# A change to a kernel

A Trainium2 kernel in Tile for eight cores. Each change is traced through the code before it is run; then its result is given, and at the end why.

## The inputs

From the reference program:

~~~python
kernel_name = 'mk_seq_postln_d1_jaxref_r4_b7ea01'
~~~

The reference program's inputs, by name, type and shape, before any split over the cores:

~~~text
L0_attn_x: bfloat16 [8, 1024, 256]
L0_attn_W_qkv: bfloat16 [16, 256, 48]
L0_attn_W_out: bfloat16 [16, 16, 256]
L0_ffn_mix_kernel: bfloat16 [3, 256]
L0_ffn_W1: bfloat16 [9, 256, 64]
L0_ffn_b1: bfloat16 [9, 64]
L0_ffn_W2: bfloat16 [9, 64, 256]
L0_ffn_b2: bfloat16 [9, 256]
L0_ffn_Wo1: bfloat16 [256, 64]
L0_ffn_bo1: bfloat16 [64]
L0_ffn_Wo2: bfloat16 [64, 9]
L0_ffn_bo2: bfloat16 [9]
L0_ffn_gamma: bfloat16 [256]
L0_ffn_beta: bfloat16 [256]
~~~

## The kernel

This version passes the check below.

~~~python
from contextlib import ExitStack
from concourse import mybir
F = mybir.dt.float32
BF = mybir.dt.bfloat16
FR = mybir.dt.float32r
I32 = mybir.dt.int32
AF = mybir.ActivationFunctionType
ALU = mybir.AluOpType
AX = mybir.AxisListType
ET = mybir.EngineType
S, D, NH, H, NP, DM = 1024, 256, 16, 16, 9, 64
CHUNKS = [(0, 25, [0, 1, 2]), (25, 24, [3, 4, 5]), (49, 15, [6, 7])]
LNBLK = [100, 128, 120]
EPS = 1e-5
NEG = -1e30
SAFE = 240.0
def input_shard_spec():
    return {"L0_attn_x": (("core_a", "core_b", "hbm"), None, None)}
def units_of_head():
    return [(kb, q) for kb in range(8) for q in range(2 * kb, 16)]
def runs_of(units):
    runs = []
    for i, (kb, q) in enumerate(units):
        if runs and runs[-1][1] == kb:
            runs[-1][3] += 1
        else:
            runs.append([i, kb, q, 1])
    return runs
def kernel(tc, ins, outs):
    nc = tc.nc
    with (
        tc.sbuf_pool(name="const", bufs=1) as cp,
        tc.sbuf_pool(name="work", bufs=2) as wp,
        tc.sbuf_pool(name="work4", bufs=4) as wq,
        tc.sbuf_pool(name="prob", bufs=5) as pp,
        ExitStack() as main,
    ):
        body(tc, nc, ins, outs[0], cp, wp, wq, pp, main)
def body(tc, nc, ins, out, cp, wp, wq, pp, main):
    x = ins["L0_attn_x"]
    mm = nc.tensor.matmul
    dve, pool, act = nc.vector, nc.gpsimd, nc.scalar
    ps = {}
    def misc(shape, dt=F):
        return ps["m"].tile(shape, dt, name="misc", tag="misc")
    x_sb = cp.tile([128, 8, D], BF, name="x_sb")
    xr = x[0].rearrange("(t p) d -> p t d", p=128)
    wraw = cp.tile([128, 2, 16, 48], BF, name="wraw")
    Wq = ins["L0_attn_W_qkv"]
    for i in range(2):
        nc.sync.dma_start(out=x_sb[:, 4 * i:4 * i + 4, :], in_=xr[:, 4 * i:4 * i + 4, :])
    for n0, n1 in ((0, 2), (2, 8)):
        for v in range(2):
            for dc in range(2):
                a, e = 8 * v + n0, 8 * v + n1
                nc.sync.dma_start(out=wraw[:, dc, a:e], in_=Wq[a:e, dc * 128:(dc + 1) * 128, :].rearrange("n p c -> p n c"))
    ld = nc.sync.dma_start
    w1b = cp.tile([128, 2, NP, DM], BF, name="w1b")
    wo1b = cp.tile([128, 2, DM], BF, name="wo1b")
    for v in range(2):
        ld(out=w1b[:, v], in_=ins["L0_ffn_W1"][:, v * 128:(v + 1) * 128, :].rearrange("n p m -> p n m"))
    ld(out=wo1b[:], in_=ins["L0_ffn_Wo1"].rearrange("(v p) m -> p v m", p=128))
    wo_sb = cp.tile([128, 2, D], BF, name="wo_sb")
    ld(out=wo_sb[:], in_=ins["L0_attn_W_out"].rearrange("n h d -> (n h) d").rearrange("(c p) d -> p c d", p=128))
    mkT = cp.tile([128, 2, 3], BF, name="mkT")
    for v in range(2):
        ld(out=mkT[:, v, :], in_=ins["L0_ffn_mix_kernel"][:, v * 128:(v + 1) * 128].rearrange("t p -> p t"))
    w2 = cp.tile([128, 5, D], BF, name="w2")
    w2f = ins["L0_ffn_W2"].rearrange("n m d -> (n m) d")
    ld(out=w2[:, 0:4, :], in_=w2f[0:512, :].rearrange("(i p) d -> p i d", p=128))
    ld(out=w2[0:64, 4, :], in_=w2f[512:576, :])
    ld(out=w2[64:73, 4, :], in_=ins["L0_ffn_b2"][:, :])
    b1b = cp.tile([128, 5], BF, name="b1b")
    b1f = ins["L0_ffn_b1"][:, :].flatten()
    ld(out=b1b[:, 0:4], in_=b1f[0:512].rearrange("(i p) -> p i", p=128))
    ld(out=b1b[0:64, 4:5], in_=b1f[512:576].unsqueeze(1))
    bo1b = cp.tile([64, 1], BF, name="bo1b")
    ld(out=bo1b[:], in_=ins["L0_ffn_bo1"][:].unsqueeze(1))
    wo2b = cp.tile([64, NP], BF, name="wo2b")
    ld(out=wo2b[:], in_=ins["L0_ffn_Wo2"][:, :])
    bo2b = cp.tile([1, NP], BF, name="bo2b")
    ld(out=bo2b[:], in_=ins["L0_ffn_bo2"][:].unsqueeze(0))
    gam = cp.tile([128, D], BF, name="gam")
    ld(out=gam[:], in_=ins["L0_ffn_gamma"][:].partition_broadcast(128))
    bet = cp.tile([1, D], BF, name="bet")
    ld(out=bet[:], in_=ins["L0_ffn_beta"][:].unsqueeze(0))
    warm = cp.tile([128, 512], BF, name="warm")
    dve.memset(warm[:], 0.0)
    idf = cp.tile([128, 128], F, name="idf")
    pool.memset(idf[:], 1.0)
    pool.affine_select(idf[:], idf[:], pattern=[[-1, 128]], compare_op=ALU.is_equal, fill=0.0, base=0, channel_multiplier=1)
    idb = cp.tile([128, 128], BF, name="idb")
    pool.memset(idb[:], 1.0)
    pool.affine_select(idb[:], idb[:], pattern=[[-1, 128]], compare_op=ALU.is_equal, fill=0.0, base=0, channel_multiplier=1)
    tiny = cp.tile([1, 2], F, name="tiny")
    act.activation(tiny[:], warm[0:1, 0:2], AF.Exp)
    head = tc.psum_pool(name="ps_head", bufs=6, reuse_waits="tile")
    ps["m"] = head.__enter__()
    warmp = tc.psum_pool(name="ps_warm", bufs=1, reuse_waits="tile")
    warmp_pool = warmp.__enter__()
    pw0 = warmp_pool.tile([128, 512], F, name="warmps")
    def keep_warm(n):
        for _ in range(n):
            mm(pw0[:], lhsT=warm[:, 0:128], rhs=warm[:], start=True, stop=True)
    keep_warm(4)
    idf4 = idf.rearrange("p (j c) -> p j c", c=32)
    mq = cp.tile([128, 1], F, name="mq")
    dve.tensor_reduce(mq[:], idf4[:, :, 0:16], axis=AX.XY, op=ALU.add)
    kone = cp.tile([128, 1], F, name="kone")
    dve.tensor_reduce(kone[:], idf4[:, :, 16:18], axis=AX.XY, op=ALU.add)
    blk = cp.tile([128, 4], BF, name="blk")
    with nc.allow_low_precision("sums of zeros and one 1"):
        dve.tensor_reduce(blk[:], idf4[:, :, :], axis=AX.X, op=ALU.add)
    negm = cp.tile([128, 128], BF, name="negm")
    pool.memset(negm[:], 0.0)
    pool.affine_select(negm[:], negm[:], pattern=[[-1, 128]], compare_op=ALU.is_ge, fill=NEG, base=0, channel_multiplier=1)
    e64 = cp.tile([128, 2, 32], BF, name="e64")
    with nc.allow_low_precision("sums of zeros and one 1"):
        dve.tensor_tensor(e64.rearrange("p h c -> p (h c)"), idb[:, 0:64], idb[:, 64:128], op=ALU.add)
    vs = cp.tile([128, 8, 16, 32], BF, name="vs")
    pool.memset(vs[:, :, :, 16:32].bitcast(F), 0.0)
    pool.memset(vs[:, :, :, 16:17], 1.0)
    sel = cp.tile([128, 2, 17], BF, name="sel")
    pool.memset(sel[:], 0.0)
    for j in range(4):
        pool.tensor_copy(sel[32 * j:32 * j + 17, j % 2, :], idb[32 * j:32 * j + 17, 32 * j:32 * j + 17])
    mdc = [cp.tile([128, 128], BF, name=f"mdc{i}") for i in range(len(CHUNKS))]
    def mask_step(ci):
        q0, w, _ = CHUNKS[ci]
        gx = wp.tile([128, 2, 2, 32], BF, name="gx", tag="gx")
        dve.memset(gx[:], 0.0)
        for h in range(2):
            dve.tensor_copy(gx[:, :, h, 0:w], idb[:, 64 * h + q0:64 * h + q0 + w].unsqueeze(1).to_broadcast([128, 2, w]))
        pm = misc([128, 128])
        mm(pm[:], lhsT=gx.rearrange("p u h c -> p (u h c)"), rhs=negm[:], start=True, stop=True)
        dve.tensor_copy(mdc[ci][:], pm[:])
    xT = cp.tile([128, 2, S], BF, name="xT")
    for hf in range(2):
        for v in range(2):
            pt = misc([128, 512], BF)
            for t in range(4):
                nc.tensor.transpose(pt[:, t * 128:(t + 1) * 128], x_sb[:, 4 * hf + t, v * 128:(v + 1) * 128], idb[:])
            (dve.tensor_copy, act.copy)[v](xT[:, v, hf * 512:(hf + 1) * 512], pt[:])
        keep_warm(2)
    wqk = cp.tile([128, 2, 4, 2, 4, 32], BF, name="wqk")
    def prep_w(eng, g):
        for c in range(2):
            for u in range(2):
                eng.tensor_copy(
                    wqk[:, :, g, c, 2 * u:2 * u + 2, :],
                    wraw.rearrange("p d (v g u) c -> p d g u v c", v=2, u=2)[:, :, g, u, :, 16 * c:16 * c + 32],
                )
    prep_w(dve, 0)
    qT = [cp.tile([128, S], BF, name=f"qT{g}") for g in range(4)]
    kT = [cp.tile([128, S], BF, name=f"kT{g}") for g in range(4)]
    qz = [[cp.tile([128, S], BF, name=f"qz{g}_{v}") for v in range(2)] for g in range(4)]
    mv2 = cp.tile([128, 2], F, name="mv2")
    for v in range(2):
        dve.tensor_reduce(mv2[:, v:v + 1], idf.rearrange("p (u v c) -> p v u c", v=2, c=32)[:, v], axis=AX.XY, op=ALU.add)
    def split_q(eng, g, h):
        for v in range(2):
            eng.tensor_scalar(qz[g][v][:, h], qT[g][:, h], mv2[:, v:v + 1], None, op0=ALU.mult)
    sq = [cp.tile([128, 2, S], BF, name=f"sq{i}") for i in range(2)]
    def proj(g, c, hf, p):
        for v in range(2):
            mm(p, lhsT=wqk[:, v, g, c].rearrange("p j c -> p (j c)"), rhs=xT[:, v, hf * 512:(hf + 1) * 512], start=(v == 0), stop=(v == 1))
    def evac_qk(g, c, hf, p):
        o = (qT, kT)[c][g][:, hf * 512:(hf + 1) * 512]
        if c == 0:
            act.activation(o, p, AF.Identity, scale=mq[:, 0:1])
        else:
            dve.tensor_scalar(o, p, mq[:, 0:1], kone[:, 0:1], op0=ALU.mult, op1=ALU.add)
    def norms(nrm, i0, i1, g):
        for i in range(i0, i1):
            mm(nrm[:, i, :], lhsT=sq[g % 2][:, i // 8, (i % 8) * 128:(i % 8 + 1) * 128], rhs=blk[:], start=True, stop=True)
    def square(g, hf):
        h = slice(hf * 512, (hf + 1) * 512)
        dve.tensor_tensor(sq[g % 2][:, 0, h], qT[g][:, h], qT[g][:, h], op=ALU.mult)
        dve.tensor_tensor(sq[g % 2][:, 1, h], kT[g][:, h], kT[g][:, h], op=ALU.mult)
    m1 = cp.tile([128, 4], F, name="m1")
    flags = [cp.tile([1, 1], I32, name=f"flag{i}") for i in range(2)]
    def set_max(g, nrm):
        dve.tensor_reduce(m1[:, g:g + 1], nrm.rearrange("p i j -> p (i j)"), axis=AX.X, op=ALU.max)
    def set_flag(i):
        pf = misc([2, 128])
        mm(pf[:], lhsT=m1[:, 2 * i:2 * i + 2], rhs=idf[:], start=True, stop=True)
        pf2 = wp.tile([2, 1], F, name="pf2", tag="pf2")
        dve.tensor_reduce(pf2[:], pf[:], axis=AX.X, op=ALU.max)
        pg = misc([1, 2])
        mm(pg[:], lhsT=pf2[:], rhs=idf[0:2, 0:2], start=True, stop=True)
        m2 = wp.tile([1, 1], F, name="m2", tag="m2")
        dve.tensor_reduce(m2[:], pg[:], axis=AX.X, op=ALU.max)
        dve.tensor_scalar(flags[i][:], m2[:], SAFE, None, op0=ALU.is_gt)
    def guard(i):
        rv = nc.values_load(flags[i][0:1, 0:1], engines={ET.PE, ET.DVE}, min_val=0, max_val=1,
                            skip_runtime_bounds_check_because="the result of a comparison, compared with 1 and not used as an address")
        with tc.If(rv == 1):
            for g in (2 * i, 2 * i + 1):
                mx = wp.tile([128, 8, 4], F, name="gmx", tag="gmx")
                mt = wp.tile([128, 1], F, name="gmt", tag="gmt")
                for j in range(4):
                    for qb in range(8):
                        n = 128 * qb + 128
                        for c in range(0, n, 512):
                            e = min(n, c + 512)
                            ps = misc([128, 512])
                            mm(ps[:, 0:e - c], lhsT=qT[g][32 * j:32 * j + 16, qb * 128:(qb + 1) * 128], rhs=kT[g][32 * j:32 * j + 16, c:e],
                               start=True, stop=True, tile_position=(32 * j, 0))
                            if e == n:
                                dve.tensor_tensor(ps[:, n - 128 - c:n - c], ps[:, n - 128 - c:n - c], negm[:], op=ALU.add)
                            dve.tensor_reduce(mx[:, qb, j:j + 1] if c == 0 else mt[:], ps[:, 0:e - c], axis=AX.X, op=ALU.max)
                            if c:
                                dve.tensor_tensor(mx[:, qb, j:j + 1], mx[:, qb, j:j + 1], mt[:], op=ALU.max)
                rr = wp.tile([128, 8, 4, 32], BF, name="grr", tag="grr")
                dve.memset(rr[:], 0.0)
                dve.tensor_scalar(rr[:, :, :, 16], mx[:], -1.0, None, op0=ALU.mult)
                dve.scalar_tensor_tensor(rr[:, :, :, 17], mx[:], -1.0, rr[:, :, :, 16], op0=ALU.mult, op1=ALU.subtract)
                for qb in range(8):
                    pt = misc([128, 128], BF)
                    nc.tensor.transpose(pt[:], rr[:, qb].rearrange("p j c -> p (j c)"), idb[:])
                    dve.tensor_tensor(qT[g][:, qb * 128:(qb + 1) * 128], qT[g][:, qb * 128:(qb + 1) * 128], pt[:], op=ALU.add)
                split_q(dve, g, slice(0, S))
    def proj_v(tt):
        p = misc([128, 2, 256])
        vps.append(p)
        for i in range(2):
            t = 2 * tt + i
            for v in range(2):
                mm(p[:, i, :], lhsT=xT[:, v, t * 128:(t + 1) * 128], rhs=wraw[:, v, :, 32:48], start=(v == 0), stop=(v == 1))
    def evac_v(t):
        (act.copy, dve.tensor_copy)[t // 2 % 2](
            vs[:, t, :, 0:16].rearrange("p (g u v) h -> p v (g u) h", u=2, v=2),
            vps[t // 2][:, t % 2].rearrange("p (v a h) -> p v a h", v=2, h=16),
        )
    vps = []
    prep_w(dve, 1)
    prep_w(pool, 2)
    prep_w(pool, 3)
    for g in range(2):
        for hf in range(2):
            h = slice(hf * 512, (hf + 1) * 512)
            for c in range(2):
                p = misc([128, 512])
                proj(g, c, hf, p[:])
                act.activation((qT, kT)[c][g][:, h], p[:], AF.Identity, scale=mq[:, 0:1], **(dict(bias=kone[:, 0:1]) if c else {}))
            square(g, hf)
            split_q(dve, g, h)
    nrm = warmp_pool.tile([128, 2, 16, 4], F, name="nrm")
    proj_v(0)
    norms(nrm[:, 0], 0, 16, 0)
    mask_step(0)
    proj_v(1)
    keep_warm(3)
    norms(nrm[:, 1], 0, 16, 1)
    dve.tensor_reduce(m1[:, 0:2], nrm.rearrange("p g i j -> p g (i j)"), axis=AX.X, op=ALU.max)
    proj_v(2)
    keep_warm(2)
    set_flag(0)
    for t in (0, 1, 2, 3):
        evac_v(t)
    proj_v(3)
    for t in (4, 5, 6, 7):
        evac_v(t)
    keep_warm(4)
    warmp.__exit__(None, None, None)
    head.__exit__(None, None, None)
    for k, nb in (("s", 2), ("b", 1), ("m", 3)):
        ps[k] = main.enter_context(tc.psum_pool(name=f"ps_{k}", bufs=nb, reuse_waits="tile"))
    guard(0)
    w1 = cp.tile([128, 2, NP * DM], FR, name="w1")
    pool.tensor_copy(w1[:], w1b.rearrange("p v n m -> p v (n m)"))
    wo1 = cp.tile([128, 2, DM], FR, name="wo1")
    pool.tensor_copy(wo1[:], wo1b[:])
    idr = cp.tile([128, 128], FR, name="idr")
    pool.tensor_copy(idr[:], idf[:])
    dg = cp.tile([128, 2, 3, 128], FR, name="dg")
    mkf = cp.tile([128, 2, 3], F, name="mkf")
    pool.tensor_copy(mkf[:], mkT[:])
    for v in range(2):
        for t in range(3):
            pool.tensor_scalar(dg[:, v, t, :], idf[:], mkf[:, v, t:t + 1], None, op0=ALU.mult)
    onesb = cp.tile([128, 2], BF, name="onesb")
    pool.memset(onesb[:], 1.0)
    oner = cp.tile([1, 128], BF, name="oner")
    pool.memset(oner[:], 1.0)
    onesf = cp.tile([1, 128], F, name="onesf")
    pool.memset(onesf[:], 1.0)
    half = cp.tile([128, 4], F, name="half")
    pool.memset(half[:], -0.5)
    cmean = cp.tile([128, 2], F, name="cmean")
    pool.memset(cmean[:], 1.0 / D)
    cmr = cp.tile([128, 2], FR, name="cmr")
    pool.tensor_copy(cmr[:], cmean[:])
    rank = cp.tile([128, 1, NP], F, name="rank")
    for i in range(NP):
        pool.memset(rank[:, 0, i:i + 1], float(NP - i))
    bo1 = cp.tile([64, 1], F, name="bo1")
    pool.tensor_copy(bo1[:], bo1b[:])
    wo2 = cp.tile([64, NP], F, name="wo2")
    pool.tensor_copy(wo2[:], wo2b[:])
    bo2 = cp.tile([1, NP], F, name="bo2")
    pool.tensor_copy(bo2[:], bo2b[:])
    x1 = cp.tile([128, 2, S + 2], FR, name="x1")
    zero2 = cp.tile([128, 2, 1], F, name="zero2")
    pool.memset(zero2[:], 0.0)
    pool.tensor_copy(x1[:, :, 0:1], zero2[:])
    pool.tensor_copy(x1[:, :, S + 1:S + 2], zero2[:])
    wmax = max(c[1] for c in CHUNKS)
    b2s = []
    for i in range(2):
        b2 = cp.tile([128, 4, wmax, 2, 16], BF, name=f"b2_{i}")
        pool.memset(b2.rearrange("p g q u a -> p (g q u a)").bitcast(F), 0.0)
        b2s.append(b2)
    hms = []
    for i in range(3):
        hm = cp.tile([128, 640], BF, name=f"hm{i}")
        pool.memset(hm[:, 576:640], 0.0)
        hms.append(hm)
    wsum = cp.tile([128, 2], F, name="wsum")
    b1f32 = cp.tile([128, 5], F, name="b1f32")
    pool.memset(b1f32[:], 0.0)
    pool.tensor_copy(b1f32[:, 0:4], b1b[:, 0:4])
    pool.tensor_copy(b1f32[0:64, 4:5], b1b[0:64, 4:5])
    b1s = cp.tile([128, 5, 16], BF, name="b1s")
    pool.memset(b1s[:], 0.0)
    for i in range(5):
        for k in range(2 if i < 4 else 1):
            pool.tensor_copy(b1s[64 * k:64 * k + 64, i, 2 * i + k:2 * i + k + 1], b1f32[64 * k:64 * k + 64, i:i + 1])
    UN = units_of_head()
    stream = []
    for ci, (q0, w, _) in enumerate(CHUNKS):
        cap = 512 // w // 2 * 2
        nt = -(-len(UN) // cap)
        U = -(-len(UN) // nt)
        U += U % 2
        tl = [UN[i:i + U] for i in range(0, len(UN), U)]
        for g in range(4):
            for i, units in enumerate(tl):
                for v in range(2):
                    stream.append(dict(ci=ci, g=g, v=v, units=units, runs=runs_of(units), first=(i == 0), last=(i == len(tl) - 1)))
    def emit_s(i):
        t = stream[i]
        q0, w, _ = CHUNKS[t["ci"]]
        g, v = t["g"], t["v"]
        s = ps["s"].tile([128, 2, 512], F, name="s", tag="s")
        first = True
        for pos, kb, qh, cnt in t["runs"]:
            for u in range(2):
                rows = slice(64 * u, 64 * u + 64)
                if qh == 2 * kb:
                    assert cnt >= 2
                    mm(
                        s[:, u, pos * w:(pos + 2) * w].rearrange("p (h c) -> p h c", c=w),
                        lhsT=mdc[t["ci"]][rows, :], rhs=e64[rows, :, 0:w],
                        start=first, stop=False, tile_position=(64 * u, 0), skip_group_check=True,
                    )
            for u in range(2):
                rows = slice(64 * u, 64 * u + 64)
                mm(
                    s[:, u, pos * w:(pos + cnt) * w],
                    lhsT=kT[g][rows, kb * 128:(kb + 1) * 128],
                    rhs=qz[g][v][rows, :].rearrange("p (a b) -> p a b", b=64)[:, qh:qh + cnt, q0:q0 + w],
                    start=(first and qh != 2 * kb), stop=True, tile_position=(64 * u, 0), skip_group_check=True,
                )
            first = False
        t["s"] = s
    def emit_e(i):
        t = stream[i]
        n = len(t["units"]) * CHUNKS[t["ci"]][1]
        p = pp.tile([128, 2, 512], BF, name="p", tag="p")
        act.activation(p[:, :, 0:n], t["s"][:, :, 0:n], AF.Exp, scale=0.25)
        t["p"] = p
    cur = {}
    def emit_av(i):
        a, b_ = stream[i], stream[i + 1]
        ci, g = a["ci"], a["g"]
        q0, w, _ = CHUNKS[ci]
        if a["first"]:
            cur["b"] = ps["b"].tile([128, 512], F, name="b", tag="b")
        b = cur["b"]
        runs = a["runs"]
        mms = [(vs, kb, qh, pos, cnt) for pos, kb, qh, cnt in runs]
        for r, (vt, kb, qh, pos, cnt) in enumerate(mms):
            for t in (a, b_):
                for u in range(2):
                    j = 2 * u + t["v"]
                    mm(
                        b[32 * j:32 * j + 32, qh * w:(qh + cnt) * w],
                        lhsT=vt[:, kb, 4 * g + j, :],
                        rhs=t["p"][:, u, pos * w:(pos + cnt) * w],
                        start=(a["first"] and r == 0), stop=(a["last"] and r == len(mms) - 1),
                        tile_position=(0, 32 * j), skip_group_check=True,
                    )
        cur["open"] = (b, 16 * w) if not a["last"] else None
        if a["last"]:
            b2 = b2s[ci % 2]
            view = b[:, 0:16 * w].rearrange("p (a b) -> p b a", b=w)
            if ci == len(CHUNKS) - 1:
                dve.tensor_copy(b2[0:64, g, 0:w, 0, :], view[0:64])
                dve.tensor_copy(b2[64:128, g, 0:w, 1, :], view[64:128])
            else:
                bb = wp.tile([128, wmax, 16], BF, name="bb", tag="bb")
                dve.tensor_copy(bb[:, 0:w, :], view)
                for u in range(2):
                    pool.tensor_copy(b2[64 * u:64 * u + 64, g, 0:w, u, :], bb[64 * u:64 * u + 64, 0:w, :])
    def post_steps(ci):
        q0, w, _ = CHUNKS[ci]
        n = 16 * w
        tok0 = 16 * q0
        b2 = b2s[ci % 2]
        L = LNBLK[ci]
        T = n // L
        st = {}
        def c_step(a, e):
            if a == 0:
                st["y"] = wp.tile([128, 2, n], FR, name="y", tag="y")
                st["yt"] = wp.tile([128, 2, n], F, name="yt", tag="yt")
            c = misc([128, e - a, 2, 17])
            for q in range(a, e):
                for g in range(4):
                    mm(c[32 * g:32 * g + 32, q - a], lhsT=b2[:, g, q].rearrange("p u a -> p (u a)"), rhs=sel[:], start=True, stop=True, tile_position=(0, 32 * g))
            r = wp.tile([128, 13, 2], F, name="r", tag="r")
            dve.reciprocal(r[:, 0:e - a, :], c[:, :, :, 16])
            dve.tensor_tensor(r[:, 0:e - a, :], r[:, 0:e - a, :], wsum[:].unsqueeze(1).to_broadcast([128, e - a, 2]), op=ALU.mult)
            dve.tensor_tensor(
                st["yt"][:, :, a * 16:e * 16].rearrange("p v (q h) -> p q v h", h=16),
                c[:, :, :, 0:16], r[:, 0:e - a, :].unsqueeze(3).to_broadcast([128, e - a, 2, 16]), op=ALU.mult)
        def y_step():
            y, yt = st["y"], st["yt"]
            ysq = wp.tile([128, 2, n], FR, name="ysq", tag="ysq")
            dve.tensor_tensor(y[:], yt[:], xT[:, :, tok0:tok0 + n], op=ALU.add)
            if over:
                act.activation(ysq[:], y[:], AF.Square)
            else:
                pool.tensor_tensor(ysq[:, 0], y[:, 0], y[:, 0], op=ALU.mult)
                dve.tensor_tensor(ysq[:, 1], y[:, 1], y[:, 1], op=ALU.mult)
            st["ysq"] = ysq
        def stat_step():
            ps = misc([128, T, 2, 2])
            for i in range(T):
                for k, src in enumerate((st["y"], st["ysq"])):
                    for v in range(2):
                        mm(ps[0:L, i, k, :], lhsT=src[:, v, i * L:(i + 1) * L], rhs=cmr[:], start=(v == 0), stop=(v == 1))
            mean = wp.tile([128, T], F, name="mean", tag="mean")
            dve.tensor_copy(mean[0:L], ps[0:L, :, 0, 0])
            var = wp.tile([128, T], F, name="var", tag="var")
            dve.tensor_tensor(var[0:L], mean[0:L], mean[0:L], op=ALU.mult)
            dve.scalar_tensor_tensor(var[0:L], ps[0:L, :, 1, 0], EPS, var[0:L], op0=ALU.add, op1=ALU.subtract)
            rr = wp.tile([128, 2, T], FR, name="rr", tag="rr")
            rs = wp.tile([128, T], F, name="rs", tag="rs")
            pool.tensor_tensor(rs[0:L], var[0:L], half[0:L, 0:T], op=ALU.pow)
            st["mean"], st["rs"], st["rr"] = mean, rs, rr
        def rr_step():
            rr, rs = st["rr"], st["rs"]
            dve.tensor_copy(rr[0:L, 0, :], rs[0:L])
            dve.scalar_tensor_tensor(rr[0:L, 1, :], st["mean"][0:L], -1.0, rs[0:L], op0=ALU.mult, op1=ALU.mult)
        def bc_step(k):
            bc = misc([128, n])
            for i in range(T):
                mm(bc[:, i * L:(i + 1) * L], lhsT=st["rr"][0:L, k, i:i + 1].to_broadcast([L, 128]), rhs=idr[0:L, 0:L], start=True, stop=True)
            if k == 0:
                dve.tensor_tensor(st["yt"][:], st["y"][:], bc[:].unsqueeze(1).to_broadcast([128, 2, n]), op=ALU.mult)
            else:
                dve.tensor_tensor(x1[:, :, 1 + tok0:1 + tok0 + n], st["yt"][:], bc[:].unsqueeze(1).to_broadcast([128, 2, n]), op=ALU.add)
        m = -(-w // (-(-w // 13)))
        steps = [(1, lambda a=a: c_step(a, min(a + m, w))) for a in range(0, w, m)]
        steps[0] = (0.75 + 0.007 * n, steps[0][1])
        return steps + [(0.8, y_step), (1.3 + 0.006 * n, stat_step), (2.4, rr_step), (0.4, lambda: bc_step(0)), (0.6, lambda: bc_step(1))]
    def ffn_steps(ci):
        tl = CHUNKS[ci][2]
        T = len(tl)
        W = 128 * T
        s0 = 128 * tl[0]
        st = {}
        def conv_step(v):
            if v == 0:
                st["xm"] = wp.tile([128, 2, W], FR, name="xm", tag="xm")
            xm = st["xm"]
            pc = misc([128, W])
            for t in range(3):
                mm(pc[:], lhsT=dg[:, v, t, :], rhs=x1[:, v, s0 + t:s0 + t + W], start=(t == 0), stop=(t == 2))
            (act.copy if over and v else dve.tensor_copy)(xm[:, v, :], pc[:])
        def o_step():
            po = misc([64, W])
            for v in range(2):
                mm(po[:], lhsT=wo1[:, v], rhs=st["xm"][:, v, :], start=(v == 0), stop=(v == 1))
            th = wp.tile([64, W], F, name="th", tag="th")
            act.activation(th[:], po[:], AF.Tanh, bias=bo1[:, 0:1])
            st["th"] = th
        def score_step():
            sc = misc([128, T, NP])
            for t in range(T):
                mm(sc[:, t, :], lhsT=st["th"][:, t * 128:(t + 1) * 128], rhs=wo2[:], start=True, stop=False)
                mm(sc[:, t, :], lhsT=onesf[:], rhs=bo2[:], start=False, stop=True)
            mx = wp.tile([128, T], F, name="mx", tag="mx")
            dve.tensor_reduce(mx[:], sc[:], axis=AX.X, op=ALU.max)
            eq = wp.tile([128, T, NP], F, name="eq", tag="eq")
            dve.tensor_tensor(eq[:], sc[:], mx[:].unsqueeze(2).to_broadcast([128, T, NP]), op=ALU.is_equal)
            dve.tensor_tensor(eq[:], eq[:], rank[:].to_broadcast([128, T, NP]), op=ALU.mult)
            dve.tensor_reduce(mx[:], eq[:], axis=AX.X, op=ALU.max)
            oh = wp.tile([128, T, NP], BF, name="oh", tag="oh")
            dve.tensor_tensor(oh[:], eq[:], mx[:].unsqueeze(2).to_broadcast([128, T, NP]), op=ALU.is_equal)
            st["oh"] = oh
            st["ob16"] = wp.tile([128, T, D], BF, name="ob16", tag="ob16")
        def h_step(t):
            oh = st["oh"]
            hm = hms[tl[t] % 3]
            pa = misc([128, 8, DM])
            for v in range(2):
                mm(pa.rearrange("p n m -> p (n m)"), lhsT=st["xm"][:, v, t * 128:(t + 1) * 128], rhs=w1[:, v, 0:512], start=(v == 0), stop=(v == 1))
            pool.tensor_copy(hm[:, 576:585], oh[:, t, :])
            dve.tensor_tensor(hm[:, 0:512].rearrange("p (n m) -> p n m", m=DM), pa[:], oh[:, t, 0:8].unsqueeze(2).to_broadcast([128, 8, DM]), op=ALU.mult)
            pb = misc([128, DM])
            for v in range(2):
                mm(pb[:], lhsT=st["xm"][:, v, t * 128:(t + 1) * 128], rhs=w1[:, v, 512:576], start=(v == 0), stop=(v == 1))
            dve.tensor_tensor(hm[:, 512:576], pb[:], oh[:, t, 8:9].to_broadcast([128, DM]), op=ALU.mult)
        def ht_step(t):
            hm = hms[tl[t] % 3]
            pt = misc([128, 5, 128], BF)
            for i in range(5):
                nc.tensor.transpose(pt[:, i, :], hm[:, i * 128:(i + 1) * 128], idb[:])
            ht = wq.tile([128, 5, 128], BF, name="ht", tag="ht")
            (act.copy if over else dve.tensor_copy)(ht[:], pt[:])
            st["ht", t] = ht
        def xt_step(t):
            px = misc([128, D])
            mm(px[:], lhsT=oner[:], rhs=bet[:], start=True, stop=False, skip_group_check=True)
            for v in range(2):
                mm(px[:, v * 128:(v + 1) * 128], lhsT=x1[:, v, 1 + s0 + t * 128:1 + s0 + (t + 1) * 128], rhs=idr[:], start=False, stop=(v == 1), skip_group_check=True)
            xtb = wq.tile([128, D], F, name="xtb", tag="xtb")
            (act.copy if over else dve.tensor_copy)(xtb[:], px[:])
            st["xtb", t] = xtb
        def z_step(t):
            z = misc([128, D])
            ht = st["ht", t]
            for v in range(2):
                mm(z[:, v * 128:(v + 1) * 128], lhsT=x1[:, v, 1 + s0 + t * 128:1 + s0 + (t + 1) * 128], rhs=idr[:], start=(v == 0), stop=False, skip_group_check=True)
            for i in range(5):
                kk = 128 if i < 4 else 73
                mm(z[:], lhsT=ht[0:kk, i, :], rhs=w2[0:kk, i, :], start=False, stop=(i == 4), skip_group_check=True)
            f = wq.tile([128, D], F, name="f", tag="f")
            bs = wq.tile([128, 6], F, name="bs", tag="bs")
            mv = wq.tile([128, 2], F, name="mv", tag="mv")
            rs = wq.tile([128, 1], F, name="rs2", tag="rs2")
            dve.bn_stats(bs[:], z[:])
            dve.bn_aggr(mv[:], bs[:])
            dve.tensor_scalar(rs[:], mv[:, 1:2], EPS, None, op0=ALU.add)
            pool.tensor_tensor(rs[:], rs[:], half[:, 0:1], op=ALU.pow)
            dve.scalar_tensor_tensor(f[:], z[:], mv[:, 0:1], gam[:], op0=ALU.subtract, op1=ALU.mult)
            st["f", t], st["rs2", t] = f, rs
        def f_step(t):
            f = st["f", t]
            dve.scalar_tensor_tensor(f[:], f[:], st["rs2", t][:, 0:1], st["xtb", t][:], op0=ALU.mult, op1=ALU.add)
            bs = wq.tile([128, 6], F, name="bs3", tag="bs3")
            mv = wq.tile([128, 2], F, name="mv3", tag="mv3")
            rs = wq.tile([128, 1], F, name="rs3", tag="rs3")
            dve.bn_stats(bs[:], f[:])
            dve.bn_aggr(mv[:], bs[:])
            dve.tensor_scalar(rs[:], mv[:, 1:2], EPS, None, op0=ALU.add)
            pool.tensor_tensor(rs[:], rs[:], half[:, 0:1], op=ALU.pow)
            st["mv3", t], st["rs3", t] = mv, rs
        def o16_step(t):
            dve.tensor_scalar(st["ob16"][:, t, :], st["f", t][:], st["mv3", t][:, 0:1], st["rs3", t][:, 0:1], op0=ALU.subtract, op1=ALU.mult)
        def send_step():
            ob16 = st["ob16"]
            ev = cp.tile([128, 8, T, D], BF, name=f"every{ci}")
            with tc.collective(replica_groups=[list(range(8))], shared_outs=[ev[:]], sems=1) as cc:
                (recv,) = cc.sems
                inc = cc.remote_dma_broadcast_einops(ev[:], ob16[:], remote_sem=recv, repeat="R p t f -> S p R t f")
                cc.wait_inc(recv, inc, acquire=[ev[:]])
            for t in range(T):
                nc.sync.dma_start(
                    out=out[:, s0 + 128 * t:s0 + 128 * (t + 1), :].rearrange("r p d -> p r d"),
                    in_=ev[:, :, t, :],
                )
        left = [T]
        def done():
            left[0] -= 1
            if not left[0]:
                send_step()
        def spawn():
            score_step()
            for t in range(T):
                chains.append([now + 1.8 + 1.5 * t, [(0, lambda t=t: h_step(t)), (0.5, lambda t=t: xt_step(t)), (1.1, lambda t=t: ht_step(t)), (1.2, lambda t=t: z_step(t)),
                                                 (2.2, lambda t=t: f_step(t)), (2.2, lambda t=t: o16_step(t)), (0, done)]])
        steps = [(1.8, lambda: conv_step(0)), (0.7, lambda: conv_step(1)), (1.2, o_step)]
        return steps + [(1.8, spawn)]
    def wsum_step():
        pw = misc([128, 4])
        for v in range(2):
            for c in range(2):
                mm(pw[:, 2 * v:2 * v + 2], lhsT=wo_sb[:, c, v * 128:(v + 1) * 128], rhs=onesb[:], start=(c == 0), stop=(c == 1))
        dve.tensor_copy(wsum[:], pw.rearrange("p (v t) -> p v t", t=2)[:, :, 0])
    def b2_step():
        pb = misc([128, D])
        for i in range(5):
            kk = 128 if i < 4 else 64
            mm(pb[64:73, :], lhsT=b1s[0:kk, i, 0:9], rhs=w2[0:kk, i, :], start=(i == 0), stop=(i == 4), tile_position=(0, 64))
        dve.tensor_tensor(w2[64:73, 4, :], pb[64:73, :], w2[64:73, 4, :], op=ALU.add)
    N = len(stream)
    chains = []
    over = False
    def proj_chain(g):
        st = {}
        def pj(hf, c):
            p = misc([128, 512])
            proj(g, c, hf, p[:])
            dve.tensor_scalar(((qT, kT)[c])[g][:, hf * 512:(hf + 1) * 512], p[:], mq[:, 0:1], kone[:, 0:1] if c else None, op0=ALU.mult, **(dict(op1=ALU.add) if c else {}))
            if c:
                square(g, hf)
            else:
                split_q(dve, g, slice(hf * 512, (hf + 1) * 512))
        def nr(a):
            if a == 0:
                st["n"] = misc([128, 16, 4])
            norms(st["n"], a, a + 8, g)
            if a:
                set_max(g, st["n"])
        return [(0.8, lambda hf=hf, c=c: pj(hf, c)) for hf in range(2) for c in range(2)] + [(1.6, lambda: nr(0)), (0, lambda: nr(8))]
    def dummy(n):
        pd = misc([128, 512])
        for _ in range(n):
            mm(pd[:], lhsT=warm[:, 0:128], rhs=warm[:], start=True, stop=True)
    def fillers(most):
        k = 0
        for ch in list(chains):
            while ch[1] and ch[0] <= now and k < most:
                f = ch[1].pop(0)[1]
                f()
                k += 1
                if ch[1]:
                    ch[0] = now + ch[1][0][0]
            if not ch[1]:
                chains.remove(ch)
        return k
    g2 = next(i for i in range(N) if stream[i]["g"] == 2)
    chains.append([0, proj_chain(2) + proj_chain(3) + [(1.0, lambda: set_flag(1))]])
    chains.append([14.0, [(0, wsum_step), (1.5, b2_step)] + [(1.5, lambda ci=ci: mask_step(ci)) for ci in range(1, len(CHUNKS))]])
    now = 0.0
    emit_s(0)
    emit_s(1)
    dummy(4)
    for t in range(N):
        now += 0.06 + 1.667e-3 * len(stream[t]["units"]) * CHUNKS[stream[t]["ci"]][1]
        emit_e(t)
        if t + 2 < N:
            if t + 2 == g2:
                guard(1)
                dummy(2)
            emit_s(t + 2)
        if t % 2 == 1:
            emit_av(t - 1)
            if stream[t]["last"] and stream[t]["g"] == 3:
                ci = stream[t]["ci"]
                steps = post_steps(ci) + ffn_steps(ci)
                chains.append([now + steps[0][0], steps])
        if not fillers(2) and t % 2 == 1:
            dummy(1)
    over = True
    while chains:
        now += 0.5
        fillers(99)
~~~

## The check

Each version is built for the chip and then run in the instruction-level simulator with its race detector on. The run must end, and the outputs must be finite and agree with the reference within bounds. A version can fail by a data race, a semaphore race, a deadlock, NaN or inf, wrong values, a read of memory that it has not written, or a refusal by the build. The simulator fills memory that was never written with NaN and refuses most reads of bytes that still belong to an earlier tile. Tile gives a tile its slot at its first write; tiles of one tag take their slots in the order in which the code first writes them, while other ready work may be reordered; a deadlock over slots is found when the kernel is built. The race detector takes semaphore waits and drains, with what follows from them, as order. Queue order serves between TensorE's matmuls and transposes, except in the row-tile case below; on another engine it does not order a compute instruction's write after an earlier compute instruction's read, whatever the distance. It also counts as data races, when nothing orders them, two engines on one PSUM bank and 32-partition quadrant, reads included; two matmuls from different row tiles of one tiling mode into one bank and quadrant; and two Pool instructions in which different Q7 cores both read or both write the same 16 partitions, the cores being counted from each operand's start partition. A wait on an engine's compute instruction covers its earlier compute instructions. Most reads of SBUF or PSUM bytes last written under another tensor's name are refused, padding included.

## Change 1, to the kernel above

~~~diff
--- before.py
+++ after.py
@@ -654,7 +654,7 @@
                 ci = stream[t]["ci"]
                 steps = post_steps(ci) + ffn_steps(ci)
                 chains.append([now + steps[0][0], steps])
-        if not fillers(2) and t % 2 == 1:
+        if t % 2 == 1 and not fillers(4):
             dummy(1)
     over = True
     while chains:
~~~

### Trace

1. The diff has one hunk, in the main stream loop. `if not fillers(2) and t % 2 == 1:` becomes `if t % 2 == 1 and not fillers(4):`. Python short-circuits, so `fillers` is not called at all on even t; on odd t it may run 4 steps instead of 2. No shape, tag or bank is named. What can move is the emission point of a chain step: `proj_chain`, `set_flag(1)`, `wsum_step`, `b2_step`, `mask_step`, post and ffn steps. Their buffers include qT/kT/qz of g=2,3, `m1`, `flags[1]`, `mdc`, and tag "misc" (3 slots).

2. Clock per trip. `units_of_head` gives 16+14+...+2 = 72 units. For chunk 0, w=25: cap = 512//25//2*2 = 20, nt = 4, U = 18. Each trip adds 0.06 + 1.667e-3*450 = 0.81015. Chunk 0 has 4 groups * 4 tiles * 2 v = 32 stream entries, 8 per group, so `g2` = 16. The test `if t + 2 == g2` therefore fires at t=14, and `guard(1)` is emitted there, before that trip's fillers.

3. Can one odd-trip call make up for the skipped even trip? In `fillers`, after each step `ch[0] = now + ch[1][0][0]`, and the while loop needs `ch[0] <= now`. A following delay above 0 stops that chain for this call, so raising the limit to 4 does not let the chain run two pj steps. Only a delay of 0 continues, as with `(0, lambda: nr(8))`.

4. Old schedule of the first chain, wake time 0: pj at t=0,1,2,3 (0.8 < 0.81 each). nr(0) waits 1.6, so t=5, with nr(8) in the same call. pj for g=3 at t=6,7,8,9. nr at t=11. `set_flag(1)` waits 1.0, so t=13. `guard(1)` at t=14 then follows the write by one trip.

5. New schedule: pj for g=2 at t=1,3,5,7. nr(0) at t=9, since two trips give 1.62 >= 1.6, and nr(8) with it. pj for g=3: (hf 0, c 0) at t=11, (hf 0, c 1) at t=13. At t=14 `guard(1)` is emitted. The remaining steps come at t=15 and 17 (pj), t=19 (nr), t=21 (`set_flag(1)`).

6. Who writes `flags[1]` before `guard(1)` reads it? `guard` does `nc.values_load(flags[i][0:1, 0:1], engines={ET.PE, ET.DVE}, ...)`. The only writer of that tile is `dve.tensor_scalar(flags[i][:], m2[:], SAFE, None, op0=ALU.is_gt)` in `set_flag`, and the only call with i=1 is the last element of the first chain, now at t=21. The earlier `set_flag(0)` writes `flags[0]`, a separate tile named flag0. No memset covers flag1. So the load at t=14 reads a tile with no earlier write in program order; dependencies follow trace order, so the later write cannot be placed ahead as its producer.

7. Does the If body matter too? With g=3 it reads `qT[3]` and `kT[3]` columns 512:1024, which are first written at t=15 and 17. That is a second read of unwritten data, conditional on the branch; the flag load itself is unconditional.

8. Does the stream read projections early? `emit_s(16)` at t=14 needs kT[2], qz[2]: all four pj are emitted by t=7. `emit_s(24)` at t=22 needs g=3: done by t=17. These close.

9. Second chain: wake at 14.0. At t=17, now = 14.58, giving `wsum_step`; t=19 `b2_step`; t=21 `mask_step(1)`; t=23 `mask_step(2)`. `emit_s(32)` reads `mdc[1]` at t=30, so it is written in time. `wsum` is written well before the first `c_step`, after t=31.

10. Misc slots: the norms tile `st["n"]` is allocated by nr(0) and last read by `set_max` in nr(8), both in one call, since the delay is 0 and the limit 4 leaves room. No new hold on the 3 slots appears there. Post chains start at t=31, and chunk 1 lasts about 32*0.78 = 25 units, ample for the seven post steps of chunk 0 before conv of chunk 1.

11. Weighing: the certain fault is the `values_load` of `flags[1]` at t=14, seven trips before its only write; the partial `qT[3]`/`kT[3]` reads come second and only in the taken branch. Whether the builder rejects a tile read before its first write, or the simulator does, is not shown by the printed lines. The forecast is a failure as a read of never-written memory.

Verdict before the run: it reads memory that it has not written, or goes out of bounds (chance of passing: 4 in 100).

### Result

The version read memory that it had not written, or went out of bounds.

~~~text
concourse.bass_interp.WorkerFailure: Worker process crashed during simulation: 1 (exit code 1), 2 (exit code 1), 3 (exit code 1), 4 (exit code 1), 5 (exit code 1), 6 (exit code 1), 7 (exit code 1), 8 (exit code 1)
Worker 1 raised RuntimeError: Attempt to read data for sbuf tensor flag1_248 (id: 56) accessed memory that's uninitialized
(The other workers' errors are in this exception's `raised`, and on stderr.)
~~~

## Trying a fix

Steps 5 and 6 found this fault: worker 1's message names `flag1_248`, the tile `flags[1]`, read uninitialized by `guard(1)` at t=14 before `set_flag(1)` at t=21. The chain has to finish by t=13 with odd-trip calls only; a zero delay before each second projection supplies that.

~~~diff
--- before.py
+++ after.py
@@ -617,5 +617,5 @@
             if a:
                 set_max(g, st["n"])
-        return [(0.8, lambda hf=hf, c=c: pj(hf, c)) for hf in range(2) for c in range(2)] + [(1.6, lambda: nr(0)), (0, lambda: nr(8))]
+        return [(0 if c else 0.8, lambda hf=hf, c=c: pj(hf, c)) for hf in range(2) for c in range(2)] + [(1.6, lambda: nr(0)), (0, lambda: nr(8))]
     def dummy(n):
         pd = misc([128, 512])
~~~

Projection pairs now come at t=1, 3, 7 and 9, norms at t=5 and 11, and `set_flag(1)` at t=13, so the flag and `qT[3]`/`kT[3]` precede `guard(1)`. Each pair takes two of the three misc slots within a limit of 4 steps. Chunk 1's post steps end at t=87, before chunk 2's start, and the four-slot tags keep their order. The remaining risk is a hidden ordering fault in the later chains, which looks small. Chance of passing: 92 in 100.

The patched version passed the check.

The run confirms that the order now holds in the simulator; the patched version was not run on a chip. It cures the fault and keeps the whole change. It gives up the spacing between the two projections of a pair. Nothing forces the chain to drain before `guard(1)`, so a later pacing change could reopen it. In the forecast, "before chunk 2's start" holds only for chunk 2's post steps: its stream entries start at t=64.

## Why change 1 failed

The check refuses a `values_load` from SBUF memory that was never written, and a load takes its data from writes traced before it, so `set_flag(1)` has to be emitted before `guard(1)`. Before the change only pacing protected these lines: `fillers` ran on every trip and reached the flag one trip before the guard.

On a chip (not run) the branch would follow arbitrary bytes, and the real flag would come too late to protect groups 2 and 3. Whether values suffer depends on how large the scores are, which no line printed settles.

The trace in hindsight. The forecast was right. Steps 3, 5 and 6 decided it and hold. The doubt in step 11, whether builder or simulator objects, is settled: the simulator raised it. The conditional reads in step 7 are also closed in the patched version, where all projections are emitted by t=9. Whether the failing run would have taken that branch is not shown, since it stopped at the flag.

To carry over. When a change slows or regroups the calls that emit queued steps, recount the trip of each step that a fixed-trip consumer needs; a larger limit per call does not help where each step's delay ends its chain's turn.
